# A change to a kernel

A Trainium2 kernel in Tile for eight cores. Each change is traced through the code before it is run; then its result is given, and at the end why.

## The inputs

From the reference program:

~~~python
kernel_name = 'mk_cond_seq_d2_seqx_r4_4821d2'
~~~

The reference program's inputs, by name, type and shape, before any split over the cores:

~~~text
x: bfloat16 [8, 512, 256]
cond_256: bfloat16 [8, 64]
L0_cond_norm_w: bfloat16 [256, 64]
L0_cond_up_w: bfloat16 [2048, 256]
L0_cond_down_w: bfloat16 [256, 1024]
L1_cond_attn_gamma_w: bfloat16 [256, 64]
L1_cond_attn_beta_w: bfloat16 [256, 64]
L1_cond_W_q: bfloat16 [256, 256]
L1_cond_W_k: bfloat16 [256, 256]
L1_cond_W_v: bfloat16 [256, 256]
L1_cond_W_o: bfloat16 [256, 256]
L1_cond_attn_alpha_w: bfloat16 [256, 64]
L1_cond_ffn_gamma_w: bfloat16 [256, 64]
L1_cond_ffn_beta_w: bfloat16 [256, 64]
L1_cond_gate_w: bfloat16 [1024, 256]
L1_cond_hidden_w: bfloat16 [1024, 256]
L1_cond_out_w: bfloat16 [256, 1024]
L1_cond_out_b: bfloat16 [256]
L1_cond_ffn_alpha_w: bfloat16 [256, 64]
~~~

## The kernel

This version passes the check below.

~~~python
import concourse.tile as tile
from concourse import mybir
from concourse.masks import make_identity
from concourse.kernels.custom_comms.mesh import tile_mesh_allgather_device
F32 = mybir.dt.float32
BF16 = mybir.dt.bfloat16
FP16 = mybir.dt.float16
ALU = mybir.AluOpType
ACT = mybir.ActivationFunctionType
AX = mybir.AxisListType
CORES = ("core_a", "core_b", "hbm")
P = 128
NT = 4
D = 256
EPS = 1e-6
class Buf:
    def __init__(self, kind, make):
        self.kind, self.make, self.ap = kind, make, None
        self.writers, self.users = [], []
    def __getitem__(self, k):
        return self.ap[k]
class Op:
    __slots__ = ("eng", "dur", "fn", "deps", "bufs", "prio", "start", "end", "left", "kind", "after")
class Plan:
    CROSS, SAME = 0.2, {"PE": 0.0, "DVE": 0.13, "ACT": 0.2, "POOL": 0.1}
    def __init__(self, slots, fill):
        self.ops, self.slots, self.fill = [], dict(slots), fill
    def op(self, eng, dur, fn, r=(), w=(), prio=0, kind="", at=0.0):
        o = Op()
        o.eng, o.dur, o.fn, o.prio, o.kind, o.after = eng, dur, fn, prio, kind, at
        deps = []
        for b in r:
            deps += b.writers
        for b in w:
            if eng != "PE":
                deps += [x for x in b.writers if x.eng == "PE"]
        o.deps = list(dict.fromkeys(deps))
        for b in w:
            b.writers.append(o)
        o.bufs = list(dict.fromkeys(list(r) + list(w)))
        for b in o.bufs:
            b.users.append(o)
        self.ops.append(o)
        return o
    def hold(self, b):
        self.early = b
    def place(self):
        free = dict(self.slots)
        eng_t = {}
        pending = {}
        for n, o in enumerate(self.ops):
            o.start = None
            o.prio = (o.prio, n)
            pending.setdefault(o.eng, []).append(o)
        held, releases = {id(self.early)}, []
        free[self.early.kind] -= 1
        t, done, last_kind = 0.0, 0, ""
        while done < len(self.ops):
            for rel in [x for x in releases if x[0] <= t]:
                releases.remove(rel)
                free[rel[1]] += 1
            progress = False
            for eng, lst in pending.items():
                if eng_t.get(eng, 0.0) > t:
                    continue
                best = None
                for o in lst:
                    if o.after > t or any(d.start is None or d.end + (self.SAME[eng] if d.eng == eng else self.CROSS) > t for d in o.deps):
                        continue
                    need = {}
                    for b in o.bufs:
                        if b.kind in free and id(b) not in held:
                            need[b.kind] = need.get(b.kind, 0) + 1
                    if any(free[k] < n for k, n in need.items()):
                        continue
                    if best is None or o.prio < best.prio:
                        best = o
                if best is None:
                    continue
                o = best
                lst.remove(o)
                o.start = t
                o.end = t + o.dur + (0.1 if eng == "PE" and o.kind != last_kind else 0.0)
                if eng == "PE":
                    last_kind = o.kind
                eng_t[eng] = o.end
                for b in o.bufs:
                    if b.kind in free and id(b) not in held:
                        held.add(id(b))
                        free[b.kind] -= 1
                    if b.kind in free and all(u.start is not None for u in b.users):
                        releases.append((max(u.end for u in b.users) + 0.2, b.kind))
                done += 1
                progress = True
            if not progress:
                nxt = [x for x in eng_t.values() if x > t] + [x[0] for x in releases]
                nxt += [o.after for l in pending.values() for o in l if o.after > t]
                nxt += [d.end + g for l in pending.values() for o in l for d in o.deps if d.start is not None for g in (self.SAME[o.eng] if d.eng == o.eng else self.CROSS,)]
                nxt = [x for x in nxt if x > t + 1e-9]
                assert nxt, "the plan is stuck"
                t = min(nxt)
        return max(o.end for o in self.ops)
    def emit(self):
        order = sorted(self.ops, key=lambda o: (o.start, o.prio))
        pe_t = 0.0
        for o in order:
            if o.eng == "PE":
                gap = o.start - pe_t
                if self.fill and gap > 0.25:
                    self.fill(gap)
                pe_t = o.end
            for b in o.bufs:
                if b.ap is None:
                    b.ap = b.make()
            o.fn()
def input_shard_spec():
    return {"x": (CORES, None, None), "cond_256": (CORES, None)}
def kernel(tc, ins, outs):
    nc = tc.nc
    V, S, G, T = nc.vector, nc.scalar, nc.gpsimd, nc.tensor
    PSUM = tile.bass.MemoryType.PSUM
    from contextlib import ExitStack
    with ExitStack() as es:
        cp = es.enter_context(tc.tile_pool(name="const", bufs=1))
        wk = es.enter_context(tc.tile_pool(name="work", bufs=2))
        misc = es.enter_context(tc.tile_pool(name="misc", bufs=2, space=PSUM))
        accp = es.enter_context(tc.tile_pool(name="acc", bufs=2, space=PSUM))
        ups = ExitStack()
        upp = ups.enter_context(tc.tile_pool(name="upp", bufs=4, space=PSUM))
        bigp = []
        def big_tile(shape, name):
            if not bigp:
                ups.close()
                bigp.append(es.enter_context(tc.tile_pool(name="big", bufs=2, space=PSUM)))
            return bigp[0].tile(shape, F32, name=name, tag="b")
        xin = ins["x"][0]
        xT = cp.tile([P, 2, 512], BF16, name="xT")
        nc.sync.dma_start_transpose(out=xT[:], in_=xin)
        names = ["L0_cond_norm_w", "L1_cond_attn_gamma_w", "L1_cond_attn_beta_w", "L1_cond_attn_alpha_w",
                 "L1_cond_ffn_gamma_w", "L1_cond_ffn_beta_w", "L1_cond_ffn_alpha_w"]
        condb = cp.tile([P, 64], BF16, name="condb")
        S.dma_start(out=condb[:], in_=ins["cond_256"][0, :].partition_broadcast(P))
        cw = cp.tile([P, 14, 64], BF16, name="cw")
        S.dma_start(out=cw[:, 0:2, :], in_=ins[names[0]].rearrange("(t p) c -> p t c", p=P))
        x = cp.tile([P, NT, D], BF16, name="x")
        G.dma_start(out=x[:], in_=xin.rearrange("(t p) d -> p t d", p=P))
        dnN = cp.tile([P, 2, 1024], BF16, name="dnN")
        S.dma_start(out=dnN[:], in_=ins["L0_cond_down_w"].rearrange("(t p) f -> p t f", p=P))
        for i, n in list(enumerate(names))[1:3]:
            G.dma_start(out=cw[:, 2 * i:2 * i + 2, :], in_=ins[n].rearrange("(t p) c -> p t c", p=P))
        outb = cp.tile([P, 2], BF16, name="outb")
        upT = [cp.tile([P, 2, 512], BF16, name=f"upT{i}") for i in range(4)]
        for i, r in enumerate((1024, 0, 1536, 512)):
            nc.sync.dma_start_transpose(out=upT[i][:], in_=ins["L0_cond_up_w"][r:r + 512, :])
        dnT = cp.tile([P, 8, D], BF16, name="dnT")
        nc.sync.dma_start_transpose(out=dnT[:], in_=ins["L0_cond_down_w"][:, :])
        wqkv = []
        for n in ("W_q", "W_k", "W_v"):
            w = cp.tile([P, 2, D], BF16, name=n)
            nc.sync.dma_start_transpose(out=w[:], in_=ins["L1_cond_" + n][:, :])
            wqkv.append(w)
        woT = cp.tile([P, 2, D], BF16, name="woT")
        nc.sync.dma_start_transpose(out=woT[:], in_=ins["L1_cond_W_o"][:, :])
        gaT = cp.tile([P, 2, 1024], BF16, name="gaT")
        nc.sync.dma_start_transpose(out=gaT[:], in_=ins["L1_cond_gate_w"][:, :])
        hiT = cp.tile([P, 2, 1024], BF16, name="hiT")
        nc.sync.dma_start_transpose(out=hiT[:], in_=ins["L1_cond_hidden_w"][:, :])
        ouT = cp.tile([P, 8, D], BF16, name="ouT")
        nc.sync.dma_start_transpose(out=ouT[:], in_=ins["L1_cond_out_w"][:, :])
        es2 = es.enter_context(ExitStack())
        E = mybir.EngineType
        es2.enter_context(tc.manual_schedule(engines={E.PE, E.Activation, E.DVE, E.Pool}))
        es2 = es.enter_context(ExitStack())
        E = mybir.EngineType
        es2.enter_context(tc.manual_schedule(engines={E.PE, E.Activation, E.DVE, E.Pool}))
        def ct(shape, dt, name):
            t_ = cp.tile(shape, dt, name=name)
            return Buf(None, lambda: t_)
        def sb(shape, dt, name, bufs):
            slots[name] = bufs
            return lambda: Buf(name, lambda: wk.tile(shape, dt, name=name, bufs=bufs))
        slots = {"m": 2, "b": 2, "O": 2, "u": 4}
        def ps(pool, tag, shape, dt, name):
            return Buf(tag, lambda: pool.tile(shape, dt, name=name, tag=tag))
        wz = cp.tile([P, 512], BF16, name="wz")
        V.memset(wz[:], 0.0)
        wps = misc.tile([P, 512], F32, name="wps", tag="m")
        for i in range(16):
            T.matmul(wps[:], wz[:, 0:P], wz[:], start=True, stop=True)
        gel = cp.tile([P, 1], BF16, name="gel")
        S.activation(gel[:], wz[:, 0:1], ACT.Gelu)
        nhalf = cp.tile([P, NT], F32, name="nhalf")
        V.memset(nhalf[:], -0.5)
        onesb = cp.tile([P, P], BF16, name="onesb")
        V.memset(onesb[:], 1.0)
        onesf = cp.tile([P, P], F32, name="onesf")
        V.memset(onesf[:], 1.0)
        onesh = cp.tile([P, P], FP16, name="onesh")
        V.memset(onesh[:], 1.0)
        cneg = cp.tile([P, P], FP16, name="cneg")
        V.memset(cneg[:], -12.0)
        wqp = []
        for i in range(2):
            wp = cp.tile([P, 2, 16, 32], BF16, name=f"wqp{i}")
            V.memset(wp[:], 0.0)
            wqp.append(wp)
        idb = cp.tile([P, P], BF16, name="idb")
        make_identity(nc, idb[:])
        idh = cp.tile([P, P], FP16, name="idh")
        G.tensor_copy(idh[:], idb[:])
        vv = cp.tile([P, NT, 16, 17], BF16, name="vv")
        V.memset(vv[:], 1.0)
        state = {"bank": None, "open": False}
        def fill(gap):
            if state["bank"] is None:
                return
            for _ in range(min(int(gap / 0.17), 12)):
                T.matmul(state["bank"][:, 272:512], wz[:, 0:P], wz[:, 0:240], start=not state["open"], stop=not state["open"], skip_group_check=True)
        pl = Plan(slots, fill)
        op = pl.op
        CV = {}
        cprod = cp.tile([P, 14, 64], F32, name="cprod")
        cv = cp.tile([P, 14], F32, name="cv")
        gmt = cp.tile([P, 4], F32, name="gm")
        def cond_vec(lo, hi, at, prio):
            b1, b2 = Buf(None, lambda: 0), Buf(None, lambda: 0)
            n = (hi - lo) * 64
            op("DVE", 0.07 + n / 960, lambda: V.tensor_tensor(cprod[:, lo:hi, :], cw[:, lo:hi, :], condb[:].unsqueeze(1).to_broadcast([P, hi - lo, 64]), ALU.mult), w=[b1], at=at, prio=prio)
            op("DVE", 0.07 + n / 960, lambda: V.tensor_reduce(cv[:, lo:hi], cprod[:, lo:hi, :], AX.X, ALU.add), r=[b1], w=[b2], prio=prio)
            return b2
        A_ALPHA = 26.0
        A_XT, A_X, A_C, A_UP, A_DN, A_W, A_FF = 4.3, 4.6, 4.5, (6.3, 7.4, 8.6, 9.8), 12.2, (13.2, 14.4, 15.5, 16.7), (19.0, 21.0, 23.0)
        rstd_m = sb([P, 1], F32, "rsm", 4)
        def rstd(ss, out, prio, n=1):
            ms = rstd_m() if n == 1 else ct([P, n], F32, "msx")
            op("POOL", 0.18, lambda: G.tensor_scalar(ms[:], ss[:], D * EPS, 0.0, ALU.add, ALU.add), r=[ss], w=[ms], prio=prio)
            op("POOL", 0.52 if n == 1 else 1.0, lambda: G.tensor_tensor(out[:], ms[:], nhalf[:, 0:n], ALU.pow), r=[ms], w=[out], prio=prio)
        ssx = ct([P, NT], F32, "ssx")
        sqx = sb([P, D], BF16, "sqx", 4)
        for t in range(NT):
            q_ = sqx()
            if t < 2:
                op("DVE", 0.335, lambda t=t, q_=q_: V.scalar_tensor_tensor(q_[:], x[:, t, :], 1.0, x[:, t, :], ALU.mult, ALU.mult, accum_out=ssx[:, t:t + 1]), w=[ssx, q_], at=A_X)
            else:
                op("ACT", 0.4, lambda t=t, q_=q_: S.activation(q_[:], x[:, t, :], ACT.Square, accum_out=ssx[:, t:t + 1]), w=[ssx, q_], at=A_X)
        rx = ct([P, NT], F32, "rx")
        rstd(ssx, rx, 0, NT)
        cb0 = cond_vec(0, 2, A_C, 0)
        nsc, xsT = ct([P, 2], F32, "nsc"), ct([P, 2, NT * P], BF16, "xsT")
        op("DVE", 0.07, lambda: V.tensor_scalar(nsc[:], cv[:, 0:2], 1.0, 16.0, ALU.add, ALU.mult), r=[cb0], w=[nsc])
        for c in range(2):
            op("DVE", 0.27, lambda c=c: V.tensor_scalar(xsT[:, c, :], xT[:, c, :], nsc[:, c:c + 1], None, ALU.mult), r=[nsc], w=[xsT])
        junk, wab, mw, sw = ct([P, 2, 1024], BF16, "junk"), ct([P, 4], F32, "wab"), ct([P, 1], F32, "mw"), ct([P, 1], F32, "sw")
        wq0, wqT, wsum = ct([P, 8 * D], FP16, "wq0"), ct([P, 8, D], FP16, "wqT"), ct([P, D], FP16, "wsum")
        wq1 = ct([P, 8 * D], FP16, "wq1")
        for i in range(4):
            js = slice(512 * (i % 2), 512 * (i % 2) + 512)
            op("ACT", 0.62, lambda i=i, js=js: S.activation(junk[:, i // 2, js], dnN[:, i // 2, js], ACT.Abs, accum_out=wab[:, i:i + 1]), w=[junk, wab], at=5.6, prio=1)
        mwp = ps(misc, "m", [P, 1], F32, "mwp")
        def mw_mm():
            for i in range(4):
                T.matmul(mwp[:], onesf[:], wab[:, i:i + 1], start=(i == 0), stop=(i == 3))
        op("PE", 0.4, mw_mm, r=[wab], w=[mwp])
        op("DVE", 0.07, lambda: V.tensor_scalar(mw[:], mwp[:], 1.0 / (1024 * 256), 1e-5, ALU.mult, ALU.max), r=[mwp], w=[mw])
        op("DVE", 0.07, lambda: V.reciprocal(sw[:], mw[:]), r=[mw], w=[sw])
        op("DVE", 0.66, lambda: V.tensor_scalar(wq0[:], dnT[:].rearrange("p a b -> p (a b)"), sw[:], 1.0, ALU.mult, ALU.min), r=[sw], w=[wq0], at=A_DN, prio=1)
        op("DVE", 0.6, lambda: V.tensor_scalar(wq1[:], wq0[:], -1.0, 1536.0, ALU.max, ALU.add), r=[wq0], w=[wq1], prio=1)
        op("DVE", 0.6, lambda: V.tensor_scalar(wqT[:].rearrange("p a b -> p (a b)"), wq1[:], -1536.0, None, ALU.add), r=[wq1], w=[wqT], prio=1)
        wsp = ps(misc, "m", [P, D], F32, "wsp")
        def wsum_mm():
            for f in range(8):
                T.matmul(wsp[:], onesh[:], wqT[:, f, :], start=(f == 0), stop=(f == 7))
        op("PE", 1.05, wsum_mm, r=[wqT], w=[wsp], prio=1)
        op("ACT", 0.27, lambda: S.copy(wsum[:], wsp[:]), r=[wsp], w=[wsum], prio=1)
        wqpb = [Buf(None, lambda: 0) for _ in range(2)]
        for i in (1, 0):
            op("POOL", 0.56, lambda i=i: G.tensor_copy(wqp[i][:, :, :, 0:16], wqkv[i][:].rearrange("p k (h e) -> p k h e", h=16)), w=[wqpb[i]], at=A_W[i], prio=1)
        dg = ct([P, 6, P], BF16, "dg")
        ab = ct([P, 2], F32, "ab")
        rows = [ct([P, D], F32, f"rows{i}") for i in range(3)]
        woS, ouS = ct([P, 2, D], BF16, "woS"), ct([P, 8, D], BF16, "ouS")
        held = []
        def late_loads():
            for i, n in list(enumerate(names))[3:]:
                G.dma_start(out=cw[:, 2 * i:2 * i + 2, :], in_=ins[n].rearrange("(t p) c -> p t c", p=P))
            G.dma_start(out=outb[:], in_=ins["L1_cond_out_b"].rearrange("(t p) -> p t", p=P))
        def alpha(prio):
            op("POOL", 3.0, late_loads, at=9.0)
            cb = cond_vec(6, 14, A_ALPHA, prio)
            gmf = Buf(None, lambda: 0)
            op("DVE", 0.07, lambda: V.tensor_scalar(gmt[:, 2:4], cv[:, 8:10], 16.0, None, ALU.mult), r=[cb], w=[gmf], prio=prio)
            op("DVE", 0.07, lambda: V.tensor_tensor(ab[:], cv[:, 12:14], outb[:], ALU.mult), r=[cb], w=[ab], prio=prio)
            for c in range(2):
                op("DVE", 0.17, lambda c=c: V.tensor_scalar(dg[:, c, :], idb[:], cv[:, 6 + c:7 + c], None, ALU.mult), r=[cb], w=[dg], prio=prio)
                op("DVE", 0.17, lambda c=c: V.tensor_scalar(dg[:, 2 + c, :], idb[:], cv[:, 12 + c:13 + c], 0.5, ALU.mult, ALU.mult), r=[cb], w=[dg], prio=prio)
                op("DVE", 0.17, lambda c=c: V.tensor_scalar(dg[:, 4 + c, :], idb[:], ab[:, c:c + 1], None, ALU.mult), r=[ab], w=[dg], prio=prio)
            for i in range(3):
                rp = ps(misc, "m", [P, D], F32, "rp")
                def mm(i=i, rp=rp):
                    for c in range(2):
                        T.matmul(rp[:, c * P:(c + 1) * P], onesb[:], dg[:, 2 * i + c, :], start=True, stop=True)
                op("PE", 0.15, mm, r=[dg], w=[rp], prio=prio)
                op("DVE", 0.33, lambda i=i, rp=rp: V.tensor_copy(rows[i][:], rp[:]), r=[rp], w=[rows[i]], prio=prio)
            op("POOL", 1.1, lambda: G.tensor_tensor(woS[:], woT[:], rows[0][:].unsqueeze(1).to_broadcast([P, 2, D]), ALU.mult), r=[rows[0]], w=[woS], prio=prio, at=A_W[3])
            for f in range(4):
                op("POOL", 1.1, lambda f=f: held.append(G.tensor_tensor(ouS[:, 2 * f:2 * f + 2, :], ouT[:, 2 * f:2 * f + 2, :], rows[1][:].unsqueeze(1).to_broadcast([P, 2, D]), ALU.mult)), r=[rows[1]], w=[ouS], prio=prio + 1, at=A_FF[2])
            return gmf
        hmk = sb([P, 1024], BF16, "h", 4)
        gemk = sb([P, 512], BF16, "ge", 4)
        hb = [hmk() for _ in range(NT)]
        vamk = sb([P, 512], BF16, "va", 2)
        def up(t, half, via_act):
            ug, uv = (ps(upp, "u", [P, 512], F32, n) for n in ("ug", "uv"))
            h = hb[t]
            def mm(u, g):
                for k in range(2):
                    T.matmul(u[:], xsT[:, k, t * P:(t + 1) * P], upT[2 * half + g][:, k, :], start=(k == 0), stop=(k == 1))
            for g, u in enumerate((ug, uv)):
                op("PE", 0.52, lambda g=g, u=u: mm(u, g), r=[xsT], w=[u], at=A_UP[2 * half + g], prio=1 + 2 * half if t < 2 else 3)
            ge = gemk()
            op("ACT", 0.58, lambda: S.activation(ge[:], ug[:], ACT.Gelu, scale=rx[:, t:t + 1]), r=[ug, rx], w=[ge], prio=0)
            hs = slice(half * 512, (half + 1) * 512)
            if via_act:
                va = vamk()
                op("ACT", 0.58, lambda: S.activation(va[:], uv[:], ACT.Copy, scale=rx[:, t:t + 1]), r=[uv, rx], w=[va], prio=0.5)
                op("DVE", 0.34, lambda: V.tensor_tensor(h[:, hs], va[:], ge[:], ALU.mult), r=[va, ge], w=[h], prio=1 if t < 2 else 3.5)
            else:
                op("DVE", 0.67, lambda: V.scalar_tensor_tensor(h[:, hs], uv[:], rx[:, t:t + 1], ge[:], ALU.mult, ALU.mult), r=[uv, ge, rx], w=[h], prio=1 if t < 2 else 3.5)
        sqmk, ssmk, rmk, hnmk, hTmk = sb([P, D], BF16, "sqn", 3), sb([P, 1], F32, "ssn", 4), sb([P, 1], F32, "rn", 4), sb([P, D], BF16, "hn", 3), sb([P, 2, P], BF16, "hT", 4)
        def norm_T(xt, xb_, gi, gbuf, bcol, act, prio):
            sq, ss, r, hn, hT = sqmk(), ssmk(), rmk(), hnmk(), hTmk()
            if act:
                op("ACT", 0.4, lambda: S.activation(sq[:], xt(), ACT.Square, accum_out=ss[:]), r=[xb_], w=[sq, ss], prio=prio)
            else:
                op("DVE", 0.34, lambda: V.scalar_tensor_tensor(sq[:], xt(), 1.0, xt(), ALU.mult, ALU.mult, accum_out=ss[:]), r=[xb_], w=[sq, ss], prio=prio)
            rstd(ss, r, prio)
            if act:
                op("ACT", 0.41, lambda: S.activation(hn[:], xt(), ACT.Copy, scale=r[:]), r=[xb_, r], w=[hn], prio=prio)
            else:
                op("POOL", 0.45, lambda: G.tensor_scalar(hn[:], xt(), r[:], 0.0, ALU.mult, ALU.add), r=[xb_, r], w=[hn], prio=prio)
            tp = ps(misc, "m", [P, 2, P], BF16, "tpn")
            def tr():
                for c in range(2):
                    T.transpose(tp[:, c, :], hn[:, c * P:(c + 1) * P], idb[:])
            op("PE", 0.15, tr, r=[hn], w=[tp], prio=prio)
            def ev(c, a):
                if a:
                    S.activation(hT[:, c, :], tp[:, c, :], ACT.Identity, scale=gmt[:, gi + c:gi + c + 1], bias=cv[:, bcol + c:bcol + c + 1])
                else:
                    V.tensor_scalar(hT[:, c, :], tp[:, c, :], gmt[:, gi + c:gi + c + 1], cv[:, bcol + c:bcol + c + 1], ALU.mult, ALU.add)
            for c in range(2):
                a = act and (c == 1 or prio < 5)
                op("ACT" if a else "DVE", 0.35 if a else 0.26, lambda c=c, a=a: ev(c, a), r=[tp, gbuf], w=[hT], prio=prio)
            return hT
        x1 = [ct([P, D], F32, f"x1_{t}") for t in range(NT)]
        qT = [ct([P, 4, P], BF16, f"qT{t}") for t in range(NT)]
        kT = [ct([P, 4, P], BF16, f"kT{t}") for t in range(NT)]
        vb = [Buf(None, lambda: 0) for t in range(NT)]
        ammk, a1mk, scmk, ysmk, qmk, qtmk = sb([P, 1], F32, "am", 4), sb([P, 1], F32, "a127", 4), sb([P, 1], F32, "sc", 4), sb([P, 1], F32, "ysc", 4), sb([P, 1024], FP16, "q", 2), sb([P, 8, P], FP16, "qt", 2)
        def chain(t, gbuf):
            p = 2 + t
            h, am, a127, sc, ysc, q, qt = hb[t], ammk(), a1mk(), scmk(), ysmk(), qmk(), qtmk()
            op("DVE", 1.14, lambda: V.tensor_reduce(am[:], h[:], AX.X, ALU.max, apply_absolute_value=True), r=[h], w=[am], prio=p)
            op("DVE", 0.07, lambda: V.tensor_scalar(a127[:], am[:], 1e-5, 1.0 / 127.0, ALU.max, ALU.mult), r=[am], w=[a127], prio=p)
            op("DVE", 0.08, lambda: V.reciprocal(sc[:], a127[:]), r=[a127], w=[sc], prio=p)
            if t == 0:
                op("DVE", 0.4, lambda: V.tensor_scalar(q[:], h[:], sc[:], 1536.0, ALU.mult, ALU.add), r=[sc, h], w=[q], prio=p)
            else:
                op("POOL", 1.1, lambda: G.tensor_scalar(q[:], h[:], sc[:], 1536.0, ALU.mult, ALU.add), r=[sc, h], w=[q], prio=p)
            op("POOL", 0.2, lambda: G.tensor_scalar(ysc[:], a127[:], mw[:], 0.0, ALU.mult, ALU.add), r=[a127, mw], w=[ysc], prio=p)
            qTp = ps(misc, "m", [P, 8, P], FP16, "qTp")
            def tr(lo):
                for f in range(lo, lo + 4):
                    T.transpose(qTp[:, f, :], q[:, f * P:(f + 1) * P], idh[:])
            for lo in (0, 4):
                op("PE", 0.27, lambda lo=lo: tr(lo), r=[q], w=[qTp], prio=p)
            op("DVE", 0.6, lambda: V.tensor_scalar(qt[:], qTp[:], 1663.0, 1408.0, ALU.min, ALU.max), r=[qTp], w=[qt], prio=p)
            yp = ps(misc, "m", [P, D], F32, "yp")
            def dn(lo):
                for f in range(lo, lo + 3):
                    if f == 0:
                        T.matmul(yp[:], cneg[:], wsum[:], start=True, stop=False)
                    else:
                        T.matmul(yp[:], qt[:, f - 1, :], wqT[:, f - 1, :], start=False, stop=(f == 8))
            for lo in (0, 3, 6):
                op("PE", 0.4, lambda lo=lo: dn(lo), r=[qt, wqT, wsum], w=[yp], prio=p)
            op("DVE", 0.4, lambda: V.scalar_tensor_tensor(x1[t][:], yp[:], ysc[:], x[:, t, :], ALU.mult, ALU.add), r=[yp, ysc], w=[x1[t]], prio=p)
            hT = norm_T(lambda: x1[t][:], x1[t], 0, gbuf, 4, True, p)
            for i, dst in ((1, kT[t]), (0, qT[t])):
                qp = ps(misc, "m", [P, 4, P], F32, "qp")
                def mm(i=i, qp=qp):
                    for cc in range(4):
                        for k in range(2):
                            T.matmul(qp[:, cc, :], wqp[i][:].rearrange("p k h e -> p k (h e)")[:, k, cc * P:(cc + 1) * P], hT[:, k, :], start=(k == 0), stop=(k == 1))
                op("PE", 0.53, mm, r=[hT, wqpb[i]], w=[qp], prio=p)
                if i == 1 or t < 2:
                    op("ACT", 0.48, lambda dst=dst, qp=qp: S.copy(dst[:], qp[:]), r=[qp], w=[dst], prio=p)
                else:
                    op("DVE", 0.6, lambda dst=dst, qp=qp: V.tensor_copy(dst[:], qp[:]), r=[qp], w=[dst], prio=p)
            vp = ps(misc, "m", [P, D], F32, "vp")
            def mmv():
                for k in range(2):
                    T.matmul(vp[:], hT[:, k, :], wqkv[2][:, k, :], start=(k == 0), stop=(k == 1))
            op("PE", 0.27, mmv, r=[hT], w=[vp], prio=p, at=A_W[2])
            op("ACT", 0.27, lambda: S.copy(vv[:, t, :, 0:16], vp[:].rearrange("p (h e) -> p h e", h=16)), r=[vp], w=[vb[t]], prio=p)
        pxmk = sb([P, 2, 4, P], BF16, "Px", 4)
        Ob = [ps(accp, "O", [P, 512], F32, "O") for _ in range(NT)]
        nblk = [0] * NT
        def unit(qi, kt, jp, prio):
            Sx = Buf("b", lambda: big_tile([P, 2, 4, P], "Sx"))
            Px = pxmk()
            ob = Ob[qi]
            def sc_():
                for cc in range(4):
                    for jj in range(2):
                        j = 2 * jp + jj
                        T.matmul(Sx[:, jj, cc, :], kT[kt][32 * j:32 * j + 32, cc, :], qT[qi][32 * j:32 * j + 32, cc, :], start=True, stop=True)
            op("PE", 0.3, sc_, r=[kT[kt], qT[qi]] + hb, w=[Sx], prio=1, kind="row")
            op("ACT", 0.91, lambda: S.activation(Px[:], Sx[:], ACT.Exp, scale=0.25), r=[Sx], w=[Px], prio=prio)
            n = nblk[qi]
            nblk[qi] += 1
            def av():
                for cc in range(4):
                    for jj in range(2):
                        hd = 4 * cc + 2 * jp + jj
                        state["bank"], state["open"] = ob.ap, True
                        T.matmul(ob[:, 17 * hd:17 * hd + 17], Px[:, jj, cc, :], vv[:, kt, hd, :], start=(n == 0 and cc == 0 and jj == 0),
                                 stop=(n == 7 and cc == 3 and jj == 1), skip_group_check=True)
                if n == 7:
                    state["bank"] = None
            op("PE", 0.23, av, r=[Px, vb[kt]], w=[ob], prio=6)
        mine = cp.tile([P, NT, D], BF16, name="mine")
        rcmk, atmk, aTmk, x2mk, xbmk, acmk, thmk, t1mk = (sb([P, 16], F32, "rc", 2), sb([P, 256], BF16, "at", 2), sb([P, 2, P], BF16, "aT", 2), sb([P, D], F32, "x2", 2), sb([P, D], F32, "xb", 2),
                                                       sb([P, 2, 512], BF16, "ac", 2), sb([P, 512], F32, "th", 2), sb([P, 512], F32, "t1", 2))
        def tail(qi, gbuf, p):
            rc, at, aT, x2, xb, ac = rcmk(), atmk(), aTmk(), x2mk(), xbmk(), acmk()
            Ov = lambda: Ob[qi][:, 0:272].rearrange("p (h e) -> p h e", h=16)
            op("DVE", 0.17, lambda: V.reciprocal(rc[:], Ov()[:, :, 16]), r=[Ob[qi]], w=[rc], prio=p)
            op("DVE", 0.35, lambda: V.tensor_tensor(at[:].rearrange("p (h e) -> p h e", h=16), Ov()[:, :, 0:16], rc[:].unsqueeze(2).to_broadcast([P, 16, 16]), ALU.mult), r=[Ob[qi], rc], w=[at], prio=p)
            tp = ps(misc, "m", [P, 2, P], BF16, "tpo")
            def tr():
                for c in range(2):
                    T.transpose(tp[:, c, :], at[:, c * P:(c + 1) * P], idb[:])
            op("PE", 0.15, tr, r=[at], w=[tp], prio=p)
            op("DVE", 0.2, lambda: V.tensor_copy(aT[:], tp[:]), r=[tp], w=[aT], prio=p)
            xp = ps(misc, "m", [P, D], F32, "xp")
            def wo():
                for k in range(2):
                    T.matmul(xp[:], aT[:, k, :], woS[:, k, :], start=(k == 0), stop=(k == 1))
            op("PE", 0.27, wo, r=[aT, woS], w=[xp], prio=p)
            op("DVE", 0.34, lambda: V.tensor_tensor(x2[:], xp[:], x1[qi][:], ALU.add), r=[xp, x1[qi]], w=[x2], prio=p)
            hT = norm_T(lambda: x2[:], x2, 2, gbuf, 10, qi == 3, p)
            op("POOL", 0.7, lambda: G.tensor_tensor(xb[:], x2[:], rows[2][:], ALU.add), r=[x2, rows[2]], w=[xb], prio=p + 0.1)
            for hf in range(2):
                ga, hi = (ps(misc, "m", [P, 4, P], F32, n) for n in ("ga", "hi"))
                th, t1 = thmk(), t1mk()
                def mm(dst, w, f):
                    for k in range(2):
                        T.matmul(dst[:, f, :], w[:, k, (hf * 4 + f) * P:(hf * 4 + f + 1) * P], hT[:, k, :], start=(k == 0), stop=(k == 1))
                def gv(b):
                    return b[:].rearrange("p a b -> p (a b)")
                for f in range(0, 4, 2):
                    op("PE", 0.28, lambda f=f, ga=ga, hf=hf, mm=mm: [mm(ga, gaT, f), mm(ga, gaT, f + 1)], r=[hT], w=[ga], prio=p, at=A_FF[0])
                op("ACT", 0.48, lambda th=th, ga=ga, gv=gv: S.activation(th[:], gv(ga), ACT.Tanh, scale=0.5), r=[ga], w=[th], prio=p)
                op("DVE", 0.66, lambda th=th, ga=ga, t1=t1, gv=gv: V.scalar_tensor_tensor(t1[:], th[:], 1.0, gv(ga), ALU.add, ALU.mult), r=[ga, th], w=[t1], prio=p)
                for f in range(0, 4, 2):
                    op("PE", 0.28, lambda f=f, hi=hi, hf=hf, mm=mm: [mm(hi, hiT, f), mm(hi, hiT, f + 1)], r=[hT], w=[hi], prio=p, at=A_FF[1])
                op("DVE", 0.62, lambda hi=hi, t1=t1, hf=hf, gv=gv: V.tensor_tensor(ac[:, hf, :], t1[:], gv(hi), ALU.mult), r=[hi, t1], w=[ac], prio=p)
            o_ = ps(misc, "m", [P, D], F32, "op")
            for fh in range(2):
                def om(fh=fh):
                    for f in range(4 * fh, 4 * fh + 4):
                        T.matmul(o_[:], ac[:, f // 4, (f % 4) * P:(f % 4 + 1) * P], ouS[:, f, :], start=(f == 0), stop=(f == 7))
                op("PE", 0.54, om, r=[ac, ouS], w=[o_], prio=p)
            op("DVE", 0.34, lambda: V.tensor_tensor(mine[:, qi, :], o_[:], xb[:], ALU.add), r=[o_, xb], prio=p)
        for t in range(NT):
            up(t, 0, t >= 1)
        gb = cond_vec(2, 6, 7.5, 1)
        gma = Buf(None, lambda: 0)
        op("DVE", 0.07, lambda: V.tensor_scalar(gmt[:, 0:2], cv[:, 2:4], 16.0, None, ALU.mult), r=[gb], w=[gma], prio=1)
        for t in range(NT):
            up(t, 1, t >= 1)
            chain(t, gma)
        gmf = alpha(8)
        units = [(0, 0), (0, 1), (1, 0), (1, 1), (0, 2), (0, 3), (1, 2), (1, 3)] + [(q, k) for q in (2, 3) for k in range(4)]
        for n, (qi, kt) in enumerate(units):
            for jp in range(2):
                unit(qi, kt, jp, 10 + n)
        for qi in range(NT):
            tail(qi, gmf, 7 + 0.2 * qi)
        fb = Buf("b", lambda: big_tile([P, 2, 512], "fb"))
        def last_bank():
            state["bank"], state["open"] = fb.ap[:, 0, :], False
        op("PE", 0.0, last_bank, r=[Ob[3]], w=[fb], prio=1)
        pl.hold(Ob[0])
        total = pl.place()
        Ob[0].ap = Ob[0].make()
        state["bank"] = Ob[0].ap
        pl.emit()
        tc.hold_ready_signals([list(range(8))], held[-1].ins)
        es2.close()
        print("PLAN", total)
        every = cp.tile([P, 8, NT * D], BF16, name="every")
        tile_mesh_allgather_device(tc, every[:], mine[:].rearrange("p t d -> p (t d)"), "R p f -> S p R f", replica_groups=[list(range(8))])
        for r in range(8):
            (nc.sync if r % 2 else S).dma_start(out=outs[0][r].rearrange("(t p) d -> p t d", p=P), in_=every[:, r, :].rearrange("p (t d) -> p t d", t=NT))
~~~

## The check

Each version is built for the chip and then run in the instruction-level simulator with its race detector on. The run must end, and the outputs must be finite and agree with the reference within bounds. A version can fail by a data race, a semaphore race, a deadlock, NaN or inf, wrong values, a read of memory that it has not written, or a refusal by the build. The simulator fills memory that was never written with NaN and refuses most reads of bytes that still belong to an earlier tile. Tile gives a tile its slot at its first write; tiles of one tag take their slots in the order in which the code first writes them, while other ready work may be reordered; a deadlock over slots is found when the kernel is built. The race detector takes semaphore waits and drains, with what follows from them, as order. Queue order serves between TensorE's matmuls and transposes, except in the row-tile case below; on another engine it does not order a compute instruction's write after an earlier compute instruction's read, whatever the distance. It also counts as data races, when nothing orders them, two engines on one PSUM bank and 32-partition quadrant, reads included; two matmuls from different row tiles of one tiling mode into one bank and quadrant; and two Pool instructions in which different Q7 cores both read or both write the same 16 partitions, the cores being counted from each operand's start partition. A wait on an engine's compute instruction covers its earlier compute instructions. Most reads of SBUF or PSUM bytes last written under another tensor's name are refused, padding included.

## Change 1, to the kernel above

~~~diff
--- before.py
+++ after.py
@@ -24,7 +24,7 @@
 class Plan:
     CROSS, SAME = 0.2, {"PE": 0.0, "DVE": 0.13, "ACT": 0.2, "POOL": 0.1}
     def __init__(self, slots, fill):
-        self.ops, self.slots, self.fill = [], dict(slots), fill
+        self.ops, self.slots, self.fill = [], slots, fill
     def op(self, eng, dur, fn, r=(), w=(), prio=0, kind="", at=0.0):
         o = Op()
         o.eng, o.dur, o.fn, o.prio, o.kind, o.after = eng, dur, fn, prio, kind, at
@@ -44,6 +44,13 @@
         return o
     def hold(self, b):
         self.early = b
+        self.taken = {b.kind: [b]}
+    def rotated(self, kind, n, t):
+        lst, size = self.taken.get(kind, []), self.slots[kind]
+        for i in range(len(lst), len(lst) + n):
+            if i >= size and not all(u.start is not None and u.end + 0.2 <= t for u in lst[i - size].users):
+                return False
+        return True
     def place(self):
         free = dict(self.slots)
         eng_t = {}
@@ -71,7 +78,7 @@
                     for b in o.bufs:
                         if b.kind in free and id(b) not in held:
                             need[b.kind] = need.get(b.kind, 0) + 1
-                    if any(free[k] < n for k, n in need.items()):
+                    if any(free[k] < n or not self.rotated(k, n, t) for k, n in need.items()):
                         continue
                     if best is None or o.prio < best.prio:
                         best = o
@@ -88,6 +95,7 @@
                     if b.kind in free and id(b) not in held:
                         held.add(id(b))
                         free[b.kind] -= 1
+                        self.taken.setdefault(b.kind, []).append(b)
                     if b.kind in free and all(u.start is not None for u in b.users):
                         releases.append((max(u.end for u in b.users) + 0.2, b.kind))
                 done += 1
@@ -228,7 +236,7 @@
             op("DVE", 0.07 + n / 960, lambda: V.tensor_tensor(cprod[:, lo:hi, :], cw[:, lo:hi, :], condb[:].unsqueeze(1).to_broadcast([P, hi - lo, 64]), ALU.mult), w=[b1], at=at, prio=prio)
             op("DVE", 0.07 + n / 960, lambda: V.tensor_reduce(cv[:, lo:hi], cprod[:, lo:hi, :], AX.X, ALU.add), r=[b1], w=[b2], prio=prio)
             return b2
-        A_ALPHA = 26.0
+        A_ALPHA = 28.0
         A_XT, A_X, A_C, A_UP, A_DN, A_W, A_FF = 4.3, 4.6, 4.5, (6.3, 7.4, 8.6, 9.8), 12.2, (13.2, 14.4, 15.5, 16.7), (19.0, 21.0, 23.0)
         rstd_m = sb([P, 1], F32, "rsm", 4)
         def rstd(ss, out, prio, n=1):
@@ -316,16 +324,16 @@
                 for k in range(2):
                     T.matmul(u[:], xsT[:, k, t * P:(t + 1) * P], upT[2 * half + g][:, k, :], start=(k == 0), stop=(k == 1))
             for g, u in enumerate((ug, uv)):
-                op("PE", 0.52, lambda g=g, u=u: mm(u, g), r=[xsT], w=[u], at=A_UP[2 * half + g], prio=1 + 2 * half if t < 2 else 3)
+                op("PE", 0.52, lambda g=g, u=u: mm(u, g), r=[xsT], w=[u], at=A_UP[2 * half + g], prio=2 + t)
             ge = gemk()
             op("ACT", 0.58, lambda: S.activation(ge[:], ug[:], ACT.Gelu, scale=rx[:, t:t + 1]), r=[ug, rx], w=[ge], prio=0)
             hs = slice(half * 512, (half + 1) * 512)
             if via_act:
                 va = vamk()
-                op("ACT", 0.58, lambda: S.activation(va[:], uv[:], ACT.Copy, scale=rx[:, t:t + 1]), r=[uv, rx], w=[va], prio=0.5)
-                op("DVE", 0.34, lambda: V.tensor_tensor(h[:, hs], va[:], ge[:], ALU.mult), r=[va, ge], w=[h], prio=1 if t < 2 else 3.5)
+                op("ACT", 0.58, lambda: S.activation(va[:], uv[:], ACT.Copy, scale=rx[:, t:t + 1]), r=[uv, rx], w=[va], prio=1)
+                op("DVE", 0.34, lambda: V.tensor_tensor(h[:, hs], va[:], ge[:], ALU.mult), r=[va, ge], w=[h], prio=2 + t)
             else:
-                op("DVE", 0.67, lambda: V.scalar_tensor_tensor(h[:, hs], uv[:], rx[:, t:t + 1], ge[:], ALU.mult, ALU.mult), r=[uv, ge, rx], w=[h], prio=1 if t < 2 else 3.5)
+                op("DVE", 0.67, lambda: V.scalar_tensor_tensor(h[:, hs], uv[:], rx[:, t:t + 1], ge[:], ALU.mult, ALU.mult), r=[uv, ge, rx], w=[h], prio=2 + t)
         sqmk, ssmk, rmk, hnmk, hTmk = sb([P, D], BF16, "sqn", 3), sb([P, 1], F32, "ssn", 4), sb([P, 1], F32, "rn", 4), sb([P, D], BF16, "hn", 3), sb([P, 2, P], BF16, "hT", 4)
         def norm_T(xt, xb_, gi, gbuf, bcol, act, prio):
             sq, ss, r, hn, hT = sqmk(), ssmk(), rmk(), hnmk(), hTmk()
@@ -363,7 +371,7 @@
             op("DVE", 1.14, lambda: V.tensor_reduce(am[:], h[:], AX.X, ALU.max, apply_absolute_value=True), r=[h], w=[am], prio=p)
             op("DVE", 0.07, lambda: V.tensor_scalar(a127[:], am[:], 1e-5, 1.0 / 127.0, ALU.max, ALU.mult), r=[am], w=[a127], prio=p)
             op("DVE", 0.08, lambda: V.reciprocal(sc[:], a127[:]), r=[a127], w=[sc], prio=p)
-            if t == 0:
+            if t <= 1:
                 op("DVE", 0.4, lambda: V.tensor_scalar(q[:], h[:], sc[:], 1536.0, ALU.mult, ALU.add), r=[sc, h], w=[q], prio=p)
             else:
                 op("POOL", 1.1, lambda: G.tensor_scalar(q[:], h[:], sc[:], 1536.0, ALU.mult, ALU.add), r=[sc, h], w=[q], prio=p)
~~~

### Trace

1. The hunks in order.
 - `Plan.__init__` keeps the `slots` dict itself instead of a copy.
 - `hold` seeds `self.taken`, and the new `rotated` gives a FIFO condition per tag.
 - `place` tests `rotated` before it picks an op, and appends each newly held buffer to `taken`.
 - `A_ALPHA` goes from 26.0 to 28.0.
 - The `up` matmuls and `h` products get prio `2 + t`, and the `va` copy goes from 0.5 to 1.
 - `q` of t=1 moves from Pool to DVE.
 - No shape, bank, pool size or access pattern changes.

2. Shared dict. `pl = Plan(slots, fill)` runs when `slots` holds only m, b, O, u. Each later `sb(...)` call runs `slots[name] = bufs`. `place` starts with `free = dict(self.slots)`, after all those calls, so the plan now also counts the SBUF rings: rsm 4, ge 4, va 2, h 4, hT 4, q 2, qt 2, Px 4, x2 2, t1 2 and so on. Tags are ring names and match `Buf(name, ...)`. `ct` buffers have kind None, which is not in `free`, so they stay outside.

3. `rotated`, by hand. Tag O has size 2. `hold(Ob[0])` gives `taken["O"] = [Ob[0]]`, and `free["O"]` becomes 1. Ob[1] has index 1, below 2, so it is admitted. Ob[2] has index 2 and needs every user of Ob[0] to have ended 0.2 before t. Ob[3] needs the same of Ob[1]. For u, the fifth tile needs the first to be finished. The release entry uses `max(u.end ...) + 0.2`, the same number, so the event that frees a slot is also a time in `nxt`. `taken` exists before `place` because `pl.hold(Ob[0])` precedes it.

4. Can emission order contradict slot order? `emit` sorts by start. A buffer takes a slot only when the buffer one ring length earlier has all its users ended, hence emitted earlier. Every slot wait therefore points backwards in one global order, and a slot cycle between engine queues cannot form in the planned ops. `wps` is written before the plan and has no later user.

5. Can the planner itself now stop at `assert nxt, "the plan is stuck"`? Begin with u and ge. `xsT` ends near 6.4, so ug(0,0) runs at about 6.64–7.16 and ug(1,0) to 7.68. Then uv(0,0), with prio 2, runs to 8.2 and uv(1,0) to 8.72: four banks. gelu(0,0) ends near 8.04, so the first bank returns at 8.24 and ug(0,1) takes it at 8.72. ug(1,1) follows at 9.24, in the bank freed at about 8.82. The order is by t, and each ge waits only for a uv of its own t. va has two slots, each freed by an `h` product whose ge was taken earlier, since gelu has prio 0. No hold-and-wait forms.

6. m against qt. A stall would need qt(0), qt(1) full, qTp(2), qTp(3) in both m slots, and `wsp` or yp still lacking a slot. wqT starts at 12.2 and takes about 1.9 of DVE time plus gaps, so `wsp` is ready near 16 with prio 1. Before q(2), DVE has three reduces of 1.14 plus the wq work, so qTp(2) comes roughly at 19. `wsp` is served first. Afterwards `dn` of a lower t outranks a later `tr`. This rests on estimated times, but the margin is some microseconds.

7. Px against O. A stall would need four Px held by query tiles 2 or 3, while Ob[0] and Ob[1] still lack units (0,3) or (1,3). After chain 2, units (0,2) and (1,2) supply four exps and (2,0) and (2,1) four more, about 7.3 of ACT time, behind a backlog of (0,1), (1,0), (1,1). Chain 3 trails chain 2 by about 3, and its kT copy has ACT prio 5, below every exp's 10+n. So kT[3] arrives before Px can fill that way.

8. Tail rings. aT has two slots. tpo(2) and tpo(3) could hold both m slots if aT(0) and aT(1) waited on `woS`, which waits on `rp`, an m tile. Alpha at 28.0 needs about 3.3 of DVE time. Tail 0 needs 16 exps, about 15 after the first scores near 21, so the rows are ready long before tail 2. In the FFN part, ga, hi, ga, hi are registered in that order and PE takes the lowest prio, so hi(0,0) follows ga(0,0) and frees t1. xp waiting for x2 depends on xb on Pool, which needs no m slot. hT index 4 needs chain hT(0), released by its v matmul.

9. Is the order of data kept? Dependencies come from `writers` at registration, untouched. `late_loads` goes out at 9.0 with prio 0, and `cond_vec(6, 14, ...)` not before 28.0, so `cw` and `outb` are written first. `Sx` still reads `hb`, so `ups.close()` comes after all u users are emitted; 4 u banks become 2 × 2 big banks, total 8. Matmul groups: the av ops of one query share prio 6 and follow kt order, so `start` at n=0 stays first and n=7 last.

10. q(1) on DVE. `V.tensor_scalar(q[:], h[:], sc[:], 1536.0, ALU.mult, ALU.add)` takes an SBUF bf16 input, an fp32 [P,1] scalar and an fp16 SBUF output. All start at partition 0, and it is the same operation as t=0, so the fp16 rounding agrees. All Vector operands in this kernel start at partition 0, so the Trainium skill's quadrant hang, which needs an instruction with two SBUF inputs starting in different quadrants, cannot arise. sc is produced on DVE just before it, and Tile issues that wait.

11. PSUM fills. `state["bank"]` follows the latest av and becomes None at n=7 before the tail reads that bank. Row tiles: `Sx[:, 0]` and `Sx[:, 1]` are separate 2 KiB banks, one row tile each, and a slot returns only after its exp has read it. No conflict on a bank arises there.

12. Weighing. The riskiest new element is the planner with many more counted rings, where a circular hold would trip the assertion during the build. The priority orders in steps 5 to 8 close the cycles examined, partly by time estimates. The rotation test itself makes the emitted order safer. The forecast is a pass, with a stuck plan as the main remaining risk.

Verdict before the run: it passes the check (chance of passing: 82 in 100).

### Result

The version passed the check.

## Why change 1 passed

A near version deadlocked:

~~~text
concourse.bass_interp.DeadlockException: Deadlock detected!
Tile Px_1025 (needed by I-1026, InstActivation from kernel.py::419) is waiting for a slot of tag 'Px' (without tag= or offset=, a tile's tag is its name) of pool 'work' (bufs=4); all of that tag's slots are held by Px_1007, Px_935, Px_963, Px_984.
Tile Sx_1033 (needed by I-1034, InstMatmult from kernel.py::417) is waiting for a slot of tag 'b' of pool 'big' (bufs=2); all of that tag's slots are held by Sx_1016, Sx_998.
If the tiles on a line above must be live at the same time, raise bufs= for their tag or give some of them another tag.
[cut]
~~~

From that version to this one:

~~~diff
--- before.py
+++ after.py
@@ -25,5 +25,5 @@
     CROSS, SAME = 0.2, {"PE": 0.0, "DVE": 0.13, "ACT": 0.2, "POOL": 0.1}
     def __init__(self, slots, fill):
-        self.ops, self.slots, self.fill = [], dict(slots), fill
+        self.ops, self.slots, self.fill = [], slots, fill
     def op(self, eng, dur, fn, r=(), w=(), prio=0, kind="", at=0.0):
         o = Op()
@@ -45,4 +45,11 @@
     def hold(self, b):
         self.early = b
+        self.taken = {b.kind: [b]}
+    def rotated(self, kind, n, t):
+        lst, size = self.taken.get(kind, []), self.slots[kind]
+        for i in range(len(lst), len(lst) + n):
+            if i >= size and not all(u.start is not None and u.end + 0.2 <= t for u in lst[i - size].users):
+                return False
+        return True
     def place(self):
         free = dict(self.slots)
@@ -72,5 +79,5 @@
                         if b.kind in free and id(b) not in held:
                             need[b.kind] = need.get(b.kind, 0) + 1
-                    if any(free[k] < n for k, n in need.items()):
+                    if any(free[k] < n or not self.rotated(k, n, t) for k, n in need.items()):
                         continue
                     if best is None or o.prio < best.prio:
@@ -89,4 +96,5 @@
                         held.add(id(b))
                         free[b.kind] -= 1
+                        self.taken.setdefault(b.kind, []).append(b)
                     if b.kind in free and all(u.start is not None for u in b.users):
                         releases.append((max(u.end for u in b.users) + 0.2, b.kind))
~~~

The easiest place to break is the `Px` ring: four slots, taken by the exp and freed only by `av`. Scores have `prio=1` and `av` has `prio=6`, so PE may issue scores ahead of the `av` that frees a slot.

In the near version `dict(slots)` copied the table while it held only m, b, O and u. `Px` was therefore not in `free`, and the plan could place a fifth exp before an earlier `av`. Its message shows this: `Px_1025` waits while `Px_1007, Px_935, Px_963, Px_984` hold all four slots, and score `Sx_1033` waits behind `Sx_1016` and `Sx_998`. Likely the `av` that would free a `Px` stands behind that score on PE, and the score waits for the stalled exp.

Here `slots` is shared, so the later `sb` calls reach `free = dict(self.slots)`. `rotated` further admits a buffer only when the one a ring length earlier has ended all its users. `emit` sorts by start, so slot waits point back to operations already emitted. This rule comes from the code. The sharing or the rotation alone was not run.

The earlier passing kernel also copied the dict; no line of its planner bounds `Px`, so likely only its planned times protected it.

On a chip. No chip run of this version is shown, and a pass in the simulator leaves that open.

The trace in hindsight. The forecast was right. Steps 2 to 4 decided it: the shared dict counts `Px` and the SBUF rings, and `rotated` makes slot waits point backwards. Step 8 is false in "Tail 0 needs 16 exps, about 15": query 0 has four units of two exps, so 8 of its own, and 12 in priority order up to unit (0,3), 12 × 0.91 = 10.9. Its conclusion stands, since tail 2 needs 24 exps in that order. Steps 6 to 8 rested on estimated times for `wsp`, `kT[3]` and the rows, and step 9's `av` order rests on the planned order too; the pass settles that the planner did not stop and values came out right in the simulator.

To carry over. When a Python planner orders instructions over Tile slots, check that every ring reaches its slot table, including rings registered after the planner object was built, and that it admits a tile only after the tile whose slot it takes has ended its last use.
